# A change to a kernel

A Trainium2 kernel in raw Bass. Each change is traced through the code before it is run; then its result is given, and at the end why.

## The inputs

From the reference program:

~~~python
kernel_name = 'mk_adj_resnorm_d2_adj_r2_0dbd99'
~~~

The reference program's inputs, by name, type and shape:

~~~text
x: float32 [128, 128, 128]
adj: float32 [128, 128]
L0_gnn_Wg0: float32 [128, 128]
L0_gnn_bg0: float32 [128]
L0_gnn_Wg1: float32 [128, 128]
L0_gnn_bg1: float32 [128]
L0_gnn_Wih: float32 [4, 512, 128]
L0_gnn_Whh: float32 [4, 512, 128]
L0_gnn_bih: float32 [4, 512]
L0_gnn_bhh: float32 [4, 512]
L1_gnn_Wq: float32 [128, 128]
L1_gnn_bq: float32 [128]
L1_gnn_Wk: float32 [128, 128]
L1_gnn_bk: float32 [128]
L1_gnn_Wv: float32 [128, 128]
L1_gnn_bv: float32 [128]
L1_gnn_Wo: float32 [128, 128]
L1_gnn_bo: float32 [128]
L1_gnn_alpha: float32 []
L1_gnn_gamma: float32 []
~~~

## The kernel

This version passes the check below. Parts that the changes do not touch are left out, as marked.

~~~python
from contextlib import ExitStack
import concourse.bass as bass
from concourse import mybir
F32 = mybir.dt.float32
F32R = mybir.dt.float32r
ALU = mybir.AluOpType
ACT = mybir.ActivationFunctionType
AX = mybir.AxisListType
NB, T, D = 128, 128, 128
GB, QB = 16, 4
NG, NQ = NB // GB, GB // QB
QW = QB * T
GW = GB * T
MAX_SKIP = 4
EPS = 1e-5
MASKED = -1e30
SCALE = float(D) ** -0.5
GI, GF, GG, GO = range(4)
STEPS = ([(1, 0, 0), (4, 0, 0), (1, 1, 0), (4, 0, 1), (1, 2, 0), (4, 0, 2), (1, 3, 0), (4, 0, 3)]
         + [(2, c, s) for s in range(2) for c in range(2)]
         + [(3, c, s) for s in range(3) for c in range(2)])
NCHUNK = {1: 4, 2: 2, 3: 2, 4: 1}
NSTEP = len(STEPS)
FILL = [
# ... lines 25 to 43 left out
START = [
# ... lines 45 to 52 left out
DRAIN = [
# ... lines 54 to 72 left out
END = [
# ... lines 74 to 83 left out
LOOP_FIRST, LOOP_ROUNDS = 3, 2
def fill(it):
    return {-1: START, NG: DRAIN, NG + 1: END}.get(it, FILL)
def order(it):
    return [job for slot in fill(it) for job in slot]
EARLY, LATE = range(2)
ACT_PARTS = {"AGG1": [("hi", 0, LATE)], "PROJ1": [("hi", 1, EARLY)], "AGG2": [("hi", 0, LATE)],
# ... lines 91 to 94 left out
DVE_PARTS = {"AGG1": [("lo", 0, LATE)], "PROJ1": [("sum", 0, LATE), ("lo", 1, EARLY)],
# ... lines 96 to 99 left out
POOL_PARTS = {"AGG1": [("split", -3, LATE)], "LN1": [("norm", 0, LATE)], "KQ": [("prepare", 0, LATE)],
              "SCORE": [("norm", 1, LATE)], "OUT": [("norm", 0, LATE)]}
SP_PARTS = {"AGG1": [("load", -4, LATE)], "OUT": [("load", 1, LATE), ("store", 2, LATE)]}
def due(parts, it, k, when=LATE):
    found = []
    for later in range(3, -5, -1):
        step, wrap = (k - later) % NSTEP, -((k - later) // NSTEP)
        slots = fill(it - wrap if isinstance(it, int) else None)
        first = sum(len(slot) for slot in slots[:step])
        for n, (stage, _, _) in enumerate(slots[step]):
            found += [(first + n, wrap, part) for part, steps, at in parts.get(stage, [])
                      if steps == later and at == when]
    return found
def graph_resnorm_kernel(nc, x, adj, Wg0, bg0, Wg1, bg1, Wih, Whh, bih, bhh,
                         Wq, bq, Wk, bk, Wv, bv, Wo, bo, alpha, gamma, out):
    with ExitStack() as ctx:
        def sb(name, cols, dt=F32, rows=128):
            return ctx.enter_context(nc.sbuf_tensor(name, [rows, cols], dt))
        def sem(name):
            return ctx.enter_context(nc.semaphore(name))
        def quad(ap):
            return ap.rearrange("p (b t) -> p b t", b=QB)
        def spread(ap):
            return ap.unsqueeze(1).to_broadcast([128, QB, 128])
        gate_bank = [ctx.enter_context(nc.psum_tensor(f"gate_bank{i}", [128, 512], F32)) for i in range(4)]
        side_bank = [ctx.enter_context(nc.psum_tensor(f"side_bank{i}", [128, 512], F32)) for i in range(4)]
        ident = sb("ident", 128)
# ... lines 127 to 141 left out
        minus_half = sb("minus_half", 8)
# ... lines 143 to 145 left out
        neg_half = sb("neg_half", 4)
# ... lines 147 to 155 left out
        final = [sb(f"final{n}", GW) for n in range(2)]
# ... lines 157 to 160 left out
        x1 = sb("x1", GW)
        stats1 = sb("stats1", NQ * QB * 6)
        stats2 = sb("stats2", NQ * QB * 6)
        moments = sb("moments", 8 * 4)
        factors1 = sb("factors1", NQ * 2 * QB)
        factors2 = sb("factors2", NQ * 2 * QB)
# ... lines 167 to 178 left out
        refined = sb("refined", QW)
        refined_parts = [sb(f"refined_{h}", QW, F32R) for h in ("hi", "lo")]
        y2 = [sb(f"y2_{n}", QW) for n in range(NQ)]
        const_loaded = sem("const_loaded")
        lstm_loaded = sem("lstm_loaded")
        setup_pe = sem("setup_pe")
        weights_transposed = sem("weights_transposed")
        weights_hi = sem("weights_hi")
        weights_lo = sem("weights_lo")
        setup_dve = sem("setup_dve")
        setup_pool = sem("setup_pool")
        xg_loaded = [sem(f"xg_loaded{q}") for q in range(NQ)]
        x1_loaded = [sem(f"x1_loaded{q}") for q in range(NQ)]
        y2_stored = [sem(f"y2_stored{q}") for q in range(NQ)]
        gate_ready = [sem(f"gate_ready{i}") for i in range(4)]
# ... lines 194 to 210 left out
        y1_factors = sem("y1_factors")
        y2_factors = sem("y2_factors")
        x1_ready = sem("x1_ready")
# ... lines 214 to 222 left out
        y2_ready = sem("y2_ready")
        def f32(ap):
            return ap.bitcast(F32)
        def wait(eng, s, value):
            if not isinstance(value, int) or value > 0:
                eng.wait_ge(s, value)
        def nth(group, q):
            return group * NQ + (q + 1)
        def counted(it, f):
            if isinstance(it, int):
                return f(it)
            first = f(LOOP_FIRST)
            rate = f(LOOP_FIRST + 1) - first
            assert all(f(LOOP_FIRST + n) == first + n * rate for n in range(2 * LOOP_ROUNDS))
            return it * rate + (first - LOOP_FIRST * rate)
        def quad_stats(stats, q, b):
            at = (q * QB + b) * 6
            return stats[:, at:at + 6]
        def bat(ap, b):
            return ap[:, b * 128:(b + 1) * 128]
        def entry(job):
            it, _, place, wrap = job
            return order(it - wrap if isinstance(it, int) else None)[place]
        def group_of(job):
            it, _, _, wrap = job
            return it - (wrap + entry(job)[2])
        def parity_of(job):
            _, parity, _, wrap = job
            return (parity - wrap - entry(job)[2]) % 2
        def in_range(group):
            return not isinstance(group, int) or 0 <= group < NG
        def present(job):
            return in_range(group_of(job))
        def find(job, stage, q, groups_back=0):
            it, parity, _, wrap = job
            behind = wrap + entry(job)[2] + groups_back
            for w in range(-1, 4):
                jobs = order(it - w if isinstance(it, int) else None)
                if (stage, q, behind - w) in jobs:
                    return it, parity, jobs.index((stage, q, behind - w)), w
            return None
        def jobs_before(it, place):
            return sum(1 for t in range(-1, it + 1) for n, (_, _, lag) in enumerate(order(t))
                       if 0 <= t - lag < NG and (t < it or n < place))
        def turn(job):
            it, _, place, wrap = job
            bank = jobs_before((it if isinstance(it, int) else LOOP_FIRST) - wrap, place) % 4
            return bank, counted(it, lambda t: jobs_before(t - wrap, place) // 4)
        def products_done(eng, job):
            bank, before = turn(job)
            wait(eng, side_ready[bank], before + 1)
        def bank_read(eng, job):
            bank, before = turn(job)
            wait(eng, side_read[bank], before + 1)
        def step_group(it, k):
            return it - (STEPS[k][0] == 4)
        def has_step(it, k):
            return in_range(step_group(it, k))
        def steps_before(it, k, kind=lambda step: True):
            return counted(it, lambda t: sum(
                1 for u in range(0, t + 1) for n, step in enumerate(STEPS)
                if kind(step) and has_step(u, n) and (u < t or n < k)))
        def is_split(step):
            return step != (4, 0, 3)
        def splits_before(it, k):
            return steps_before(it, k, is_split)
        def gate_uses(it, gate, k):
            return steps_before(it, k, lambda step: gate != GF or step[2] > 0)
        def lane(p, chunk):
            return {1: 0, 4: 1}.get(p, chunk)
        def cell_of(p, chunk):
            return packed(cell[:, lane(p, chunk) * 512:(lane(p, chunk) + 1) * 512], p)
        def window(tile, p, chunk, s):
            nb = GB // NCHUNK[p]
            nw = T // p
            return tile[:, chunk * nb * T:(chunk + 1) * nb * T].rearrange(
                "h (b t) -> h b t", b=nb)[:, :, s:s + p * (nw - 1) + 1:p]
        def packed(tile, p):
            nb = GB // NCHUNK[p]
            nw = T // p
            return tile[:, 0:nb * nw].rearrange("h (b w) -> h b w", b=nb)
        def gate_tile(it, k, gate):
            turn_of = steps_before(it if isinstance(it, int) else LOOP_FIRST, k) % 2
            at = (turn_of * 4 + gate) * 512
            return gates[:, at:at + 512]
        def w_index(p, gate):
            return (p - 1) * 4 + gate
        raw_ih, raw_hh = final[1], x1
        raw = gates
        raw_at = {n: raw[:, i * 128:(i + 1) * 128] for i, n in enumerate(
            ("adj", "Wq", "Wk", "Wv", "Wo", "Wg0", "Wg1", "bg0", "bg1", "bo"))}
        transposed = raw[:, 1280:1792]
        adjT_f, wqT, wkT, wvT = (transposed[:, i * 128:(i + 1) * 128] for i in range(4))
        bq_wide = raw[:, 1792:1920]
# ... lines 317 to 324 left out
        row_sum, parent, keep, row_const = (columns[:, i:i + 1] for i in range(5, 9))
        bih_rows = raw[0:16, 2816:2944]
        bhh_rows = raw[0:16, 2944:3072]
        N_CONST = 15
        (PE_TRANSPOSED, PE_FOLDED, PE_SHIFTS, PE_MIXT, PE_OUTBIAS) = range(1, 6)
        PE_BIAS = 6
        LSTM_JOBS = [("ih", 1), ("ih", 2), ("hh", 2), ("ih", 3), ("hh", 3), ("ih", 4), ("hh", 4)]
        GATE_PARTS = [(0, 2, 0.5), (2, 3, 1.0), (3, 4, 0.5)]
        DVE_TRANSPOSED, DVE_WIDE = 1, 4
        def lstm_scale(kind, p, s):
            return s if kind == "ih" and p == 1 else 0.5 * s
        def lstm_dst(kind, p, half_index):
            w, base = (wih, (p - 1) * 4) if kind == "ih" else (whh, (p - 2) * 4)
            return w[half_index][:, base * 128:(base + 4) * 128]
        DVE_AP = 9
        DVE_MIXT = 10
        DVE_SHIFT_ROWS = 11
        DVE_BIAS_ROWS = 12
        SETUP_DVE = 35
        def weights_due(it, k):
            if isinstance(it, int) and (it, k) == (-1, 4):
                return [0]
            return [k] if isinstance(it, int) and it == 0 and 1 <= k < len(LSTM_JOBS) else []
        block = ctx.enter_context(nc.Block())
        def iterations(eng, body):
            for it in range(-1, LOOP_FIRST):
                body(it, it % 2)
            with eng.Fori(0, LOOP_ROUNDS) as pair:
                body(pair * 2 + LOOP_FIRST, LOOP_FIRST % 2)
                body(pair * 2 + (LOOP_FIRST + 1), (LOOP_FIRST + 1) % 2)
            for it in range(LOOP_FIRST + 2 * LOOP_ROUNDS, NG + 2 + 1):
                body(it, it % 2)
        x_quads = x.rearrange("(n b) t d -> n t b d", b=QB)
        out_quads = out.rearrange("(n b) t d -> n t b d", b=QB)
        @block.sync
        def _(sp):
            def load_const(dst, src):
                sp.dma_start(dst, src).then_inc(const_loaded, 16)
            with nc.allow_non_contiguous_dma(reason="bias columns, 4 bytes each"):
                load_const(raw_at["adj"], adj)
                for name, w in (("Wq", Wq), ("Wk", Wk), ("Wv", Wv), ("Wo", Wo), ("Wg0", Wg0), ("Wg1", Wg1)):
                    load_const(raw_at[name], w)
                for name, b in (("bg0", bg0), ("bg1", bg1), ("bo", bo)):
                    load_const(raw_at[name], b.rearrange("(a d) -> a d", a=1).to_broadcast([128, 128]))
                for col, b in ((bq_col, bq), (bk_col, bk), (bv_col, bv)):
                    load_const(col, b.rearrange("(d a) -> d a", a=1))
                for col, b in ((alpha_col, alpha), (gamma_col, gamma)):
                    load_const(col, b.rearrange("(a d) -> a d", a=1).to_broadcast([128, 1]))
                for q in range(NQ):
                    sp.dma_start(quad(xg[:, q * QW:(q + 1) * QW]), x_quads[q]).then_inc(xg_loaded[q], 16)
                sp.dma_start(raw_ih[:].rearrange("r (g h) -> r g h", g=16),
                             Wih.rearrange("p (g r) h -> r (p g) h", g=4)).then_inc(lstm_loaded, 16)
                sp.dma_start(raw_hh[:].rearrange("r (g h) -> r g h", g=16),
                             Whh.rearrange("p (g r) h -> r (p g) h", g=4)).then_inc(lstm_loaded, 16)
                sp.dma_start(bih_rows, bih.rearrange("p (g h) -> (p g) h", g=4)).then_inc(lstm_loaded, 16)
                sp.dma_start(bhh_rows, bhh.rearrange("p (g h) -> (p g) h", g=4)).then_inc(lstm_loaded, 16)
            def body(it, parity):
                for k in range(NSTEP):
                    if isinstance(it, int) and (it, k) == (0, 12):
                        sp.wait_ge(weights_lo, 3 * len(LSTM_JOBS))
                        for q in range(NQ):
                            sp.dma_start(quad(x1[:, q * QW:(q + 1) * QW]), x_quads[q]).then_inc(x1_loaded[q], 16)
                    for place, wrap, part in due(SP_PARTS, it, k):
                        job = (it, parity, place, wrap)
                        stage, q, _ = entry(job)
                        g = group_of(job)
                        cols = slice(q * QW, (q + 1) * QW)
                        if not present(job):
                            continue
                        if stage == "AGG1":
                            if isinstance(g, int) and g == 0:
                                continue
                            wait(sp, x_split, nth(g - 1, q))
                            sp.dma_start(quad(xg[:, cols]), x_quads[g * NQ + q]).then_inc(xg_loaded[q], 16)
                        elif part == "load":
                            if not in_range(g + 1):
                                continue
                            bank_read(sp, job)
                            sp.dma_start(quad(x1[:, cols]), x_quads[(g + 1) * NQ + q]).then_inc(x1_loaded[q], 16)
                        else:
                            wait(sp, y2_ready, nth(g, q))
                            sp.dma_start(out_quads[g * NQ + q], quad(y2[q][:])).then_inc(y2_stored[q], 16)
            iterations(sp, body)
            for q in range(NQ):
                sp.wait_ge(y2_stored[q], 16 * NG)
        @block.gpsimd
        def _(pool):
            pool.memset(minus_half[:], -0.5).then_inc(setup_pool, 1)
            pool.memset(one[:], 1.0).then_inc(setup_pool, 1)
            pool.memset(inv_d[:], 1.0 / D).then_inc(setup_pool, 1)
            pool.memset(eps[:], EPS).then_inc(setup_pool, 1)
            pool.memset(neg_half[:], -0.5).then_inc(setup_pool, 1)
            pool.memset(ident[:], 0.0).then_inc(setup_pool, 1)
            pool.wait_ge(setup_pool, 6)
            pool.affine_select(out=ident[:], in_=ident[:], compare_op=ALU.not_equal, fill=1.0,
                               base=0, pattern=[[-1, 128]], channel_multiplier=1).then_inc(setup_pool, 1)
            chain_length = 5
            norms = [0]
            def body(it, parity):
                if isinstance(it, int) and it == LOOP_FIRST + 2 * LOOP_ROUNDS:
                    norms[0] += (LOOP_ROUNDS - 1) * 2 * 2 * NQ
                def step(ins, n):
                    ins.then_inc(pool_step, 1)
                    done = norms[0] * chain_length + n
                    if not isinstance(it, int):
                        done = it * (2 * NQ * chain_length) + (done - (LOOP_FIRST + (parity != LOOP_FIRST % 2)) * 2 * NQ * chain_length)
                    pool.wait_ge(pool_step, done)
                def norm_factors(stats, q, factors, ready):
                    st = stats[:, q * QB * 6:(q + 1) * QB * 6].rearrange("p (b s) -> p b s", s=6)
                    m = moments[:].rearrange("p (k b) -> p k b", b=QB)
                    pair = moments[:, 0:8].rearrange("p (k b) -> p b k", b=QB)
                    tt = pool.tensor_tensor
                    tt(m[:, 4], st[:, :, 2], st[:, :, 5], ALU.add)
                    step(tt(pair, st[:, :, 1:5:3], minus_half[:].rearrange("p (b k) -> p b k", b=QB), ALU.mult), 1)
                    tt(m[:, 5], m[:, 4], inv_d[:], ALU.mult)
                    tt(m[:, 2], m[:, 0], m[:, 1], ALU.add)
                    step(tt(m[:, 3], m[:, 0], m[:, 1], ALU.subtract), 2)
                    tt(m[:, 4], m[:, 5], eps[:], ALU.add)
                    step(tt(m[:, 6], m[:, 3], m[:, 3], ALU.mult), 3)
                    step(tt(m[:, 7], m[:, 4], m[:, 6], ALU.add), 4)
                    step(tt(factors[:, q * 8:q * 8 + 4], m[:, 7], neg_half[:], ALU.pow), 5)
                    tt(factors[:, q * 8 + 4:q * 8 + 8], m[:, 2], factors[:, q * 8:q * 8 + 4],
                       ALU.mult).then_inc(ready, 1)
                    norms[0] += 1
                def split_x(job, q):
                    g = group_of(job)
                    n = q % 2
                    src = xg[:, q * QW:(q + 1) * QW]
                    wait(pool, xg_loaded[q], 16 * (g + 1))
                    before = find(job, "AGG1", (q - 2) % NQ, int(q < 2))
                    if before and present(before):
                        bank_read(pool, before)
                    pool.tensor_tensor(xs[n][0][:], src, one[:].to_broadcast([128, QW]), ALU.mult).then_inc(x_hi, 1)
                    wait(pool, x_hi, nth(g, q))
                    pool.tensor_tensor(xs[n][1][:], src, f32(xs[n][0][:]), ALU.subtract).then_inc(x_split, 1)
                for k in range(NSTEP):
                    for place, wrap, part in due(POOL_PARTS, it, k):
# ... lines 462 to 464 left out
                        if not present(job):
                            continue
                        if stage == "AGG1":
                            split_x(job, q)
                        elif stage == "LN1":
                            wait(pool, y1_stats, nth(g, q))
                            norm_factors(stats1, q, factors1, y1_factors)
                        elif stage == "KQ":
                            src = x1[:, q * QW:(q + 1) * QW]
                            wait(pool, x1_ready, nth(g, q))
                            wait(pool, row_ready, nth(g, q) - 1)
                            pool.tensor_tensor(quad(row_product[:]), quad(src), spread(query_row[:]),
                                               ALU.mult).then_inc(row_product_ready, 1)
                            wait(pool, y2_stored[q], 16 * g)
                            pool.tensor_tensor(quad(y2[q][:]), quad(src), spread(out_bias[:]),
                                               ALU.add).then_inc(y2_base, 1)
                        elif stage == "SCORE":
                            wait(pool, exp_inverse, nth(g, q))
                            pool.tensor_tensor(quad(prob[:]), quad(expo[:]),
                                               exp_inv[:].unsqueeze(2).to_broadcast([128, QB, 128]),
                                               ALU.mult).then_inc(prob_ready, 1)
                        else:
                            wait(pool, y2_stats, nth(g, q))
                            norm_factors(stats2, q, factors2, y2_factors)
            iterations(pool, body)
        @block.scalar
        def _(act):
            def copy(dst, src, **kw):
                return act.activation(dst, src, ACT.Copy, **kw)
            def split_weights(j):
                kind, p = LSTM_JOBS[j]
                act.wait_ge(weights_transposed, j + 1)
                for a, b, s in GATE_PARTS:
                    copy(lstm_dst(kind, p, 0)[:, a * 128:b * 128], gate_bank[GF][:, a * 128:b * 128],
                         scale=lstm_scale(kind, p, s)).then_inc(weights_hi, 1)
            def side_part(job, part):
                stage, q, _ = entry(job)
                bank = side_bank[turn(job)[0]][:]
                g = group_of(job)
                h2 = [tile[:, q * QW:(q + 1) * QW] for tile in state[parity_of(job)]]
                done = act_hi.get(stage)
                if stage in ("AGG1", "AGG2", "XT", "VAL", "PT"):
                    dst = {"AGG1": agg1, "AGG2": agg2, "XT": x1T[q % 2], "VAL": value[q % 2], "PT": probT}[stage]
                    products_done(act, job)
                    copy(dst[0][:], bank).then_inc(done, 1)
                elif stage in ("LN1", "OUT"):
                    tile, factors, known, ready = (
                        (x1[:, q * QW:(q + 1) * QW], factors1, y1_factors, x1_ready) if stage == "LN1"
                        else (y2[q], factors2, y2_factors, y2_ready))
                    wait(act, known, nth(g, q))
                    for b in range(QB):
                        at = q * 8 + b
                        ins = act.activation(bat(tile, b), bat(tile, b), ACT.Identity,
                                             scale=factors[:, at:at + 1], bias=factors[:, at + 4:at + 5])
                    ins.then_inc(ready, 1)
                elif stage == "KQ" and part == "shift":
                    wait(act, row_product_ready, nth(g, q))
                    for b in range(QB):
                        ins = copy(bat(row_product, b), bat(row_product, b),
                                   accum_out=row_shift[:, q * QB + b:q * QB + b + 1])
                    ins.then_inc(row_ready, 1)
                elif stage == "KQ":
                    products_done(act, job)
                    act.activation(query[0][:], bank, ACT.Identity, bias=key_bias[:, 0:1]).then_inc(done, 1)
                elif stage in ("PROJ1", "PROJ2"):
                    bank_read(act, job)
                    src, dst = (sum1[:], h1[0][:]) if stage == "PROJ1" else (sum2[:], h2[0])
                    act.activation(dst, src, ACT.Relu).then_inc(done, 1)
                elif part == "exp":
                    wait(act, score_max, nth(g, q))
                    for b in range(QB):
                        ins = act.activation(bat(expo, b), bat(score, b), ACT.Exp, bias=neg_max[:, b:b + 1],
                                             accum_out=exp_sum[:, b:b + 1])
                    ins.then_inc(exp_ready, 1)
                else:
                    bank_read(act, job)
                    copy(refined_parts[0][:], refined[:]).then_inc(done, 1)
            def side_parts(it, parity, k, when):
                for place, wrap, part in due(ACT_PARTS, it, k, when):
                    if present((it, parity, place, wrap)):
                        side_part((it, parity, place, wrap), part)
            def body(it, parity):
                for k, (p, c, s) in enumerate(STEPS):
                    if has_step(it, k):
                        for gate in (GI, GG, GF, GO):
                            if gate == GF and s == 0:
                                continue
                            wait(act, gate_ready[gate], gate_uses(it, gate, k) + 1)
                            act.activation(packed(gate_tile(it, k, gate), p), packed(gate_bank[gate], p), ACT.Tanh,
                                           bias=gate_bias[:, w_index(p, gate):w_index(p, gate) + 1]
                                           ).then_inc(gate_read[gate], 1)
                    side_parts(it, parity, k, EARLY)
                    if has_step(it, k):
                        wait(act, cell_ready, steps_before(it, k) + 1)
                        act.activation(packed(cell_tanh, p), cell_of(p, c), ACT.Tanh, scale=0.5
                                       ).then_inc(cell_tanh_ready, 1)
                    side_parts(it, parity, k, LATE)
                    for j in weights_due(it, k):
                        split_weights(j)
            iterations(act, body)
        @block.vector
        def _(dve):
            count = [0]
            def done(ins):
                count[0] += 1
                ins.then_inc(setup_dve, 1)
            def own():
                dve.wait_ge(setup_dve, count[0])
            ts, tt, stt, cp = dve.tensor_scalar, dve.tensor_tensor, dve.scalar_tensor_tensor, dve.tensor_copy
            dve.wait_ge(const_loaded, 16 * N_CONST)
            dve.wait_ge(setup_pe, PE_TRANSPOSED)
            done(cp(transposed, side_bank[0][:]))
            done(cp(bq_wide, bq_col.to_broadcast([128, 128])))
# ... lines 578 to 625 left out
            done(ts(mask_bias[:], mask_bias[:], row_const, None, ALU.add))
            dve.wait_ge(setup_pe, PE_OUTBIAS)
            done(cp(out_bias[:], gate_bank[0][:, 0:128]))
            dve.wait_ge(setup_pe, PE_BIAS)
            done(ts(gate_bias[:], gate_bank[1][:, 0:16], 0.5, None, ALU.mult))
            own()
            done(cp(gate_bias[:, 2:16:4], gate_bank[1][:, 2:16:4]))
            assert count[0] == SETUP_DVE, count[0]
            def split_weights(j):
                kind, p = LSTM_JOBS[j]
                dve.wait_ge(weights_hi, 3 * (j + 1))
                for a, b, s in GATE_PARTS:
                    cols = slice(a * 128, b * 128)
                    stt(out=lstm_dst(kind, p, 1)[:, cols], in0=gate_bank[GF][:, cols],
                        scalar=lstm_scale(kind, p, s), in1=f32(lstm_dst(kind, p, 0)[:, cols]),
                        op0=ALU.mult, op1=ALU.subtract).then_inc(weights_lo, 1)
            def side_part(job, part):
                stage, q, _ = entry(job)
                number, _ = turn(job)
                bank = side_bank[number][:]
                read = side_read[number]
                g = group_of(job)
                h2 = [tile[:, q * QW:(q + 1) * QW] for tile in state[parity_of(job)]]
                if stage in ("AGG1", "AGG2", "XT", "VAL", "PT"):
                    dst = {"AGG1": agg1, "AGG2": agg2, "XT": x1T[q % 2], "VAL": value[q % 2], "PT": probT}[stage]
                    wait(dve, act_hi[stage], nth(g, q))
                    tt(dst[1][:], bank, f32(dst[0][:]), ALU.subtract).then_inc(read, 1)
                elif stage == "KQ":
                    wait(dve, act_hi[stage], nth(g, q))
                    stt(out=query[1][:], in0=bank, scalar=key_bias[:, 0:1], in1=f32(query[0][:]),
                        op0=ALU.add, op1=ALU.subtract).then_inc(read, 1)
                elif stage in ("PROJ1", "PROJ2"):
                    total, const = (sum1, bias1) if stage == "PROJ1" else (sum2, bias2)
                    if part == "sum":
                        if isinstance(g, int) and g == 0:
                            wait(dve, h1_split if stage == "PROJ1" else h2_split, nth(g, q) - 1)
                        products_done(dve, job)
                        tt(quad(total[:]), quad(bank), spread(const[:]), ALU.add).then_inc(read, 1)
# ... lines 664 to 720 left out
            def new_hidden(it, k, parity):
                p, c, s = STEPS[k]
                to = packed(gate_tile(it, k, GO), p)
                parity = (parity - (p == 4)) % 2
                kept = s == p - 1
                full = window(final[parity], p, c, s) if kept else packed(fresh, p)
                count = steps_before(it, k) + 1
                wait(dve, gate_read[GO], gate_uses(it, GO, k) + 1)
                wait(dve, cell_tanh_ready, count)
                stt(out=full, in0=to, scalar=1.0, in1=packed(cell_tanh, p), op0=ALU.add, op1=ALU.mult
                    ).then_inc(h_full, 1)
                if not is_split((p, c, s)):
                    return
                hi, lo = ((window(t, p, c, s) for t in state[parity]) if kept
                          else (packed(t, p) for t in hidden[lane(p, c)]))
                wait(dve, h_full, count)
                cp(hi, full).then_inc(h_hi, 1)
                wait(dve, h_hi, splits_before(it, k) + 1)
                tt(lo, full, f32(hi), ALU.subtract).then_inc(h_split, 1)
            def side_parts(it, parity, k, when):
                for place, wrap, part in due(DVE_PARTS, it, k, when):
                    if present((it, parity, place, wrap)):
                        side_part((it, parity, place, wrap), part)
            def body(it, parity):
                for k in range(NSTEP):
                    if has_step(it, k):
                        new_cell(it, k)
                    side_parts(it, parity, k, EARLY)
                    if has_step(it, k):
                        new_hidden(it, k, parity)
                    side_parts(it, parity, k, LATE)
                    for j in weights_due(it, k):
                        split_weights(j)
            iterations(dve, body)
        @block.tensor
        def _(pe):
            def mm(dst, lhsT, rhs, start, stop):
                return nc.tensor.matmul(dst, lhsT, rhs, start=start, stop=stop)
            pe.wait_ge(const_loaded, 16 * N_CONST)
            pe.wait_ge(setup_pool, 7)
            for i, name in enumerate(("adj", "Wq", "Wk", "Wv")):
                ins = nc.tensor.transpose(bat(side_bank[0], i), raw_at[name], ident[:])
            ins.then_inc(setup_pe, 1)
            pe.wait_ge(setup_dve, DVE_WIDE)
            mm(side_bank[3][:, 128:256], bk_wide, wqT, True, True)
            mm(side_bank[1][:, 0:128], adjT_f, raw_at["bg0"], True, True)
            mm(side_bank[1][:, 128:256], raw_at["bg1"], adjT_f, True, True)
            mm(side_bank[1][:, 256:384], wqT, wkT, True, True)
            mm(side_bank[1][:, 384:512], wvT, raw_at["Wo"], True, True).then_inc(setup_pe, 1)
            mm(side_bank[2][:, 0:128], bv_wide, raw_at["Wo"], True, True)
            mm(side_bank[2][:, 128:129], wkT, bq_col, True, True)
            mm(side_bank[2][:, 130:131], bq_wide, bk_col, True, True).then_inc(setup_pe, 1)
            pe.wait_ge(setup_dve, DVE_AP)
            nc.tensor.transpose(side_bank[3][:, 0:128], mixing, ident[:]).then_inc(setup_pe, 1)
            pe.wait_ge(setup_dve, DVE_SHIFT_ROWS)
            mm(gate_bank[0][:, 0:128], mixT_f, shift_rows, True, True).then_inc(setup_pe, 1)
            pe.wait_ge(setup_dve, DVE_BIAS_ROWS)
            nc.tensor.transpose(gate_bank[1][:, 0:16], bih_rows, ident[0:16, 0:16]).then_inc(setup_pe, 1)
            pe.wait_ge(setup_dve, SETUP_DVE)
            def transpose_weights(j):
                kind, p = LSTM_JOBS[j]
                if j > 0:
                    pe.wait_ge(weights_lo, 3 * j)
                src = raw_ih if kind == "ih" else raw_hh
                for gate in range(4):
                    ins = nc.tensor.transpose(bat(gate_bank[GF], gate), bat(src, w_index(p, gate)), ident[:])
                ins.then_inc(weights_transposed, 1)
            def three(dst, a, b, start, stop):
                mm(dst, a[0], b[0], start, False)
                mm(dst, a[0], b[1], False, False)
                return mm(dst, a[1], b[0], False, stop)
            def both(pair, cut):
                return [cut(t) for t in pair]
            def side_job(job):
                stage, q, _ = entry(job)
                number, before = turn(job)
                bank = side_bank[number]
                g = group_of(job)
                wait(pe, side_read[number], before)
                def per_batch(a, b_of):
                    for i in range(QB):
                        ins = three(bat(bank, i), both(a, lambda t: bat(t, i)), b_of(i), True, True)
                    return ins
                if stage == "AGG1":
                    wait(pe, x_split, nth(g, q))
                    ins = per_batch(xs[q % 2], lambda i: both(adjT, lambda t: t[:]))
                elif stage == "PROJ1":
                    bank_read(pe, find(job, "AGG1", q))
                    ins = per_batch(agg1, lambda i: both(wg0, lambda t: t[:]))
                elif stage == "AGG2":
                    wait(pe, h1_split, nth(g, q))
                    ins = per_batch(h1, lambda i: both(adjT, lambda t: t[:]))
                elif stage == "PROJ2":
                    bank_read(pe, find(job, "AGG2", q))
                    ins = three(bank[:], both(wg1, lambda t: t[:]), both(agg2, lambda t: t[:]), True, True)
                elif stage == "LN1":
                    wait(pe, h_full, steps_before(g + 1, STEPS.index((4, 0, 3))) + 1)
                    for i in range(QB):
                        ins = nc.tensor.transpose(bat(bank, i), bat(final[parity_of(job)], q * QB + i), ident[:])
                elif stage == "XT":
                    wait(pe, x1_ready, nth(g, q))
                    for i in range(QB):
                        ins = nc.tensor.transpose(bat(bank, i), bat(x1, q * QB + i), ident[:])
                elif stage == "KQ":
                    bank_read(pe, find(job, "XT", q))
                    ins = three(bank[:], both(kq, lambda t: t[:]), both(x1T[q % 2], lambda t: t[:]), True, True)
                elif stage == "VAL":
                    ins = per_batch(x1T[q % 2], lambda i: both(vo, lambda t: t[:]))
                elif stage == "SCORE":
                    bank_read(pe, find(job, "KQ", q))
                    ins = per_batch(query, lambda i: both(x1T[q % 2], lambda t: bat(t, i)))
                elif stage == "PT":
                    wait(pe, prob_ready, nth(g, q))
                    for i in range(QB):
                        ins = nc.tensor.transpose(bat(bank, i), bat(prob, i), ident[:])
                elif stage == "PV":
                    needed = {turn(ref)[0]: ref for ref in sorted(
                        (find(job, "PT", q), find(job, "VAL", q)), key=lambda ref: (-ref[3], ref[2]))}
                    for at, ref in needed.items():
                        if at != number:
                            bank_read(pe, ref)
                    ins = per_batch(probT, lambda i: both(value[q % 2], lambda t: bat(t, i)))
                else:
                    wait(pe, refined_split, nth(g, q))
                    ins = three(bank[:], both(mixT, lambda t: t[:]), both(refined_parts, lambda t: t[:]), True, True)
                ins.then_inc(side_ready[number], 1)
            def lstm_step(it, k, parity):
                p, c, s = STEPS[k]
                used = [g for g in (GI, GG, GF, GO) if g != GF or s > 0]
                own_state = state[(parity - (p == 4)) % 2]
                if isinstance(it, int) and step_group(it, k) == 0:
                    kind = "ih" if s == 0 else "hh"
                    pe.wait_ge(weights_lo, 3 * (LSTM_JOBS.index((kind, p)) + 1))
                if p == 1:
                    wait(pe, h2_split, nth(it, c))
                elif p == 4:
                    wait(pe, h_split, splits_before(it, 0))
                else:
                    end = (1, 2 * c + 1, 0) if p == 2 else (2, c, 1)
                    wait(pe, h_split, splits_before(it, STEPS.index(end)) + 1)
                inputs = both(own_state, lambda t: window(t, p, c, s))
                for gate in used:
                    at = w_index(p, gate)
                    wait(pe, gate_read[gate], gate_uses(it, gate, k))
                    ins = three(packed(gate_bank[gate], p), both(wih, lambda t: bat(t, at)), inputs, True, s == 0)
                    if s == 0:
                        ins.then_inc(gate_ready[gate], 1)
                if s > 0:
                    wait(pe, h_split, splits_before(it, STEPS.index((p, c, s - 1))) + 1)
                    for gate in used:
                        at = (p - 2) * 4 + gate
                        three(packed(gate_bank[gate], p), both(whh, lambda t: bat(t, at)),
                              both(hidden[lane(p, c)], lambda t: packed(t, p)), False, True).then_inc(gate_ready[gate], 1)
            def body(it, parity):
                for k in range(NSTEP):
                    if has_step(it, k):
                        lstm_step(it, k, parity)
                    slots = fill(it if isinstance(it, int) else None)
                    first = sum(len(slot) for slot in slots[:k])
                    for place in range(first, first + len(slots[k])):
                        if present((it, parity, place, 0)):
                            side_job((it, parity, place, 0))
                    for j in weights_due(it, k):
                        transpose_weights(j)
            iterations(pe, body)
_INS = ['x', 'adj', 'L0_gnn_Wg0', 'L0_gnn_bg0', 'L0_gnn_Wg1', 'L0_gnn_bg1', 'L0_gnn_Wih', 'L0_gnn_Whh',
        'L0_gnn_bih', 'L0_gnn_bhh', 'L1_gnn_Wq', 'L1_gnn_bq', 'L1_gnn_Wk', 'L1_gnn_bk', 'L1_gnn_Wv',
        'L1_gnn_bv', 'L1_gnn_Wo', 'L1_gnn_bo', 'L1_gnn_alpha', 'L1_gnn_gamma']
def kernel(**inputs):
    import numpy as _np
# ... lines 891 to 895 left out
    for name in _INS:
        a = _np.ascontiguousarray(inputs[name]).reshape(_np.shape(inputs[name]) or (1,))
        arrays[f"in_{name}_dram"] = a
        args.append(nc.dram_tensor(f"in_{name}_dram", a.shape, _mybir.dt.from_np(a.dtype), kind="ExternalInput").ap())
    args.append(nc.dram_tensor("out_0_dram", (NB, T, D), F32, kind="ExternalOutput").ap())
# ... lines 901 to 904 left out
~~~

## The check

Each version is built for the chip and then run in the instruction-level simulator with its race detector on. The run must end, and the outputs must be finite and agree with the reference within bounds. A version can fail by a data race, a semaphore race, a deadlock, NaN or inf, wrong values, a read of memory that it has not written, or a refusal by the build. The simulator fills memory that was never written with NaN and refuses most reads of bytes that still belong to an earlier tile.

## Change 1, to the kernel above

~~~diff
--- before.py
+++ after.py
@@ -182,9 +182,7 @@
         const_loaded = sem("const_loaded")
         lstm_loaded = sem("lstm_loaded")
         setup_pe = sem("setup_pe")
-        weights_transposed = sem("weights_transposed")
-        weights_hi = sem("weights_hi")
-        weights_lo = sem("weights_lo")
+        setup_act = sem("setup_act")
         setup_dve = sem("setup_dve")
         setup_pool = sem("setup_pool")
         xg_loaded = [sem(f"xg_loaded{q}") for q in range(NQ)]
@@ -253,6 +251,9 @@
             return not isinstance(group, int) or 0 <= group < NG
         def present(job):
             return in_range(group_of(job))
+        def scalar_applies(job):
+            it, _, _, wrap = job
+            return isinstance(it, int) and it - wrap >= NG
         def find(job, stage, q, groups_back=0):
             it, parity, _, wrap = job
             behind = wrap + entry(job)[2] + groups_back
@@ -307,7 +308,7 @@
             return gates[:, at:at + 512]
         def w_index(p, gate):
             return (p - 1) * 4 + gate
-        raw_ih, raw_hh = final[1], x1
+        raw_ih, raw_hh = final
         raw = gates
         raw_at = {n: raw[:, i * 128:(i + 1) * 128] for i, n in enumerate(
             ("adj", "Wq", "Wk", "Wv", "Wo", "Wg0", "Wg1", "bg0", "bg1", "bo"))}
@@ -328,7 +329,8 @@
         N_CONST = 15
         (PE_TRANSPOSED, PE_FOLDED, PE_SHIFTS, PE_MIXT, PE_OUTBIAS) = range(1, 6)
         PE_BIAS = 6
-        LSTM_JOBS = [("ih", 1), ("ih", 2), ("hh", 2), ("ih", 3), ("hh", 3), ("ih", 4), ("hh", 4)]
+        PE_LSTM = 7
+        LSTM_JOBS = [("ih", 1), ("ih", 2), ("ih", 3), ("ih", 4), ("hh", 2), ("hh", 3), ("hh", 4)]
         GATE_PARTS = [(0, 2, 0.5), (2, 3, 1.0), (3, 4, 0.5)]
         DVE_TRANSPOSED, DVE_WIDE = 1, 4
         def lstm_scale(kind, p, s):
@@ -340,11 +342,7 @@
         DVE_MIXT = 10
         DVE_SHIFT_ROWS = 11
         DVE_BIAS_ROWS = 12
-        SETUP_DVE = 35
-        def weights_due(it, k):
-            if isinstance(it, int) and (it, k) == (-1, 4):
-                return [0]
-            return [k] if isinstance(it, int) and it == 0 and 1 <= k < len(LSTM_JOBS) else []
+        SETUP_DVE = 35 + 3 * len(LSTM_JOBS)
         block = ctx.enter_context(nc.Block())
         def iterations(eng, body):
             for it in range(-1, LOOP_FIRST):
@@ -378,12 +376,10 @@
                              Whh.rearrange("p (g r) h -> r (p g) h", g=4)).then_inc(lstm_loaded, 16)
                 sp.dma_start(bih_rows, bih.rearrange("p (g h) -> (p g) h", g=4)).then_inc(lstm_loaded, 16)
                 sp.dma_start(bhh_rows, bhh.rearrange("p (g h) -> (p g) h", g=4)).then_inc(lstm_loaded, 16)
+                for q in range(NQ):
+                    sp.dma_start(quad(x1[:, q * QW:(q + 1) * QW]), x_quads[q]).then_inc(x1_loaded[q], 16)
             def body(it, parity):
                 for k in range(NSTEP):
-                    if isinstance(it, int) and (it, k) == (0, 12):
-                        sp.wait_ge(weights_lo, 3 * len(LSTM_JOBS))
-                        for q in range(NQ):
-                            sp.dma_start(quad(x1[:, q * QW:(q + 1) * QW]), x_quads[q]).then_inc(x1_loaded[q], 16)
                     for place, wrap, part in due(SP_PARTS, it, k):
                         job = (it, parity, place, wrap)
                         stage, q, _ = entry(job)
@@ -418,34 +414,42 @@
             pool.wait_ge(setup_pool, 6)
             pool.affine_select(out=ident[:], in_=ident[:], compare_op=ALU.not_equal, fill=1.0,
                                base=0, pattern=[[-1, 128]], channel_multiplier=1).then_inc(setup_pool, 1)
-            chain_length = 5
-            norms = [0]
+            chain = [0]
+            chain_per_iteration = 2 * NQ * 6
             def body(it, parity):
                 if isinstance(it, int) and it == LOOP_FIRST + 2 * LOOP_ROUNDS:
-                    norms[0] += (LOOP_ROUNDS - 1) * 2 * 2 * NQ
-                def step(ins, n):
+                    chain[0] += (LOOP_ROUNDS - 1) * 2 * chain_per_iteration
+                def step(ins):
                     ins.then_inc(pool_step, 1)
-                    done = norms[0] * chain_length + n
+                    chain[0] += 1
+                    done = chain[0]
                     if not isinstance(it, int):
-                        done = it * (2 * NQ * chain_length) + (done - (LOOP_FIRST + (parity != LOOP_FIRST % 2)) * 2 * NQ * chain_length)
+                        first = LOOP_FIRST + (parity != LOOP_FIRST % 2)
+                        done = it * chain_per_iteration + (done - first * chain_per_iteration)
                     pool.wait_ge(pool_step, done)
-                def norm_factors(stats, q, factors, ready):
+                def normalise(job, stats, factors, known, tile, ready):
+                    q = entry(job)[1]
+                    factors = factors[:, q * 8:q * 8 + 8]
                     st = stats[:, q * QB * 6:(q + 1) * QB * 6].rearrange("p (b s) -> p b s", s=6)
                     m = moments[:].rearrange("p (k b) -> p k b", b=QB)
                     pair = moments[:, 0:8].rearrange("p (k b) -> p b k", b=QB)
                     tt = pool.tensor_tensor
                     tt(m[:, 4], st[:, :, 2], st[:, :, 5], ALU.add)
-                    step(tt(pair, st[:, :, 1:5:3], minus_half[:].rearrange("p (b k) -> p b k", b=QB), ALU.mult), 1)
+                    step(tt(pair, st[:, :, 1:5:3], minus_half[:].rearrange("p (b k) -> p b k", b=QB), ALU.mult))
                     tt(m[:, 5], m[:, 4], inv_d[:], ALU.mult)
                     tt(m[:, 2], m[:, 0], m[:, 1], ALU.add)
-                    step(tt(m[:, 3], m[:, 0], m[:, 1], ALU.subtract), 2)
+                    step(tt(m[:, 3], m[:, 0], m[:, 1], ALU.subtract))
                     tt(m[:, 4], m[:, 5], eps[:], ALU.add)
-                    step(tt(m[:, 6], m[:, 3], m[:, 3], ALU.mult), 3)
-                    step(tt(m[:, 7], m[:, 4], m[:, 6], ALU.add), 4)
-                    step(tt(factors[:, q * 8:q * 8 + 4], m[:, 7], neg_half[:], ALU.pow), 5)
-                    tt(factors[:, q * 8 + 4:q * 8 + 8], m[:, 2], factors[:, q * 8:q * 8 + 4],
-                       ALU.mult).then_inc(ready, 1)
-                    norms[0] += 1
+                    step(tt(m[:, 6], m[:, 3], m[:, 3], ALU.mult))
+                    step(tt(m[:, 7], m[:, 4], m[:, 6], ALU.add))
+                    rstd = factors[:, 0:4]
+                    step(tt(rstd, m[:, 7], neg_half[:], ALU.pow))
+                    if scalar_applies(job):
+                        tt(factors[:, 4:8], m[:, 2], rstd, ALU.mult).then_inc(known, 1)
+                    else:
+                        step(tt(quad(tile), quad(tile), m[:, 2].unsqueeze(2).to_broadcast([128, QB, 128]), ALU.add))
+                        tt(quad(tile), quad(tile), rstd.unsqueeze(2).to_broadcast([128, QB, 128]),
+                           ALU.mult).then_inc(ready, 1)
                 def split_x(job, q):
                     g = group_of(job)
                     n = q % 2
@@ -468,7 +472,7 @@
                             split_x(job, q)
                         elif stage == "LN1":
                             wait(pool, y1_stats, nth(g, q))
-                            norm_factors(stats1, q, factors1, y1_factors)
+                            normalise(job, stats1, factors1, y1_factors, x1[:, q * QW:(q + 1) * QW], x1_ready)
                         elif stage == "KQ":
                             src = x1[:, q * QW:(q + 1) * QW]
                             wait(pool, x1_ready, nth(g, q))
@@ -485,18 +489,17 @@
                                                ALU.mult).then_inc(prob_ready, 1)
                         else:
                             wait(pool, y2_stats, nth(g, q))
-                            norm_factors(stats2, q, factors2, y2_factors)
+                            normalise(job, stats2, factors2, y2_factors, y2[q][:], y2_ready)
             iterations(pool, body)
         @block.scalar
         def _(act):
             def copy(dst, src, **kw):
                 return act.activation(dst, src, ACT.Copy, **kw)
-            def split_weights(j):
-                kind, p = LSTM_JOBS[j]
-                act.wait_ge(weights_transposed, j + 1)
+            for j, (kind, p) in enumerate(LSTM_JOBS):
+                act.wait_ge(setup_pe, PE_LSTM + j)
                 for a, b, s in GATE_PARTS:
-                    copy(lstm_dst(kind, p, 0)[:, a * 128:b * 128], gate_bank[GF][:, a * 128:b * 128],
-                         scale=lstm_scale(kind, p, s)).then_inc(weights_hi, 1)
+                    copy(lstm_dst(kind, p, 0)[:, a * 128:b * 128], side_bank[j % 4][:, a * 128:b * 128],
+                         scale=lstm_scale(kind, p, s)).then_inc(setup_act, 1)
             def side_part(job, part):
                 stage, q, _ = entry(job)
                 bank = side_bank[turn(job)[0]][:]
@@ -508,6 +511,8 @@
                     products_done(act, job)
                     copy(dst[0][:], bank).then_inc(done, 1)
                 elif stage in ("LN1", "OUT"):
+                    if not scalar_applies(job):
+                        return
                     tile, factors, known, ready = (
                         (x1[:, q * QW:(q + 1) * QW], factors1, y1_factors, x1_ready) if stage == "LN1"
                         else (y2[q], factors2, y2_factors, y2_ready))
@@ -559,8 +564,6 @@
                         act.activation(packed(cell_tanh, p), cell_of(p, c), ACT.Tanh, scale=0.5
                                        ).then_inc(cell_tanh_ready, 1)
                     side_parts(it, parity, k, LATE)
-                    for j in weights_due(it, k):
-                        split_weights(j)
             iterations(act, body)
         @block.vector
         def _(dve):
@@ -630,15 +633,16 @@
             done(ts(gate_bias[:], gate_bank[1][:, 0:16], 0.5, None, ALU.mult))
             own()
             done(cp(gate_bias[:, 2:16:4], gate_bank[1][:, 2:16:4]))
+            for j, (kind, p) in enumerate(LSTM_JOBS):
+                for n, (a, b, s) in enumerate(GATE_PARTS):
+                    dve.wait_ge(setup_act, 3 * j + n + 1)
+                    if n == 0:
+                        dve.wait_ge(setup_act, 3 * (j + 1))
+                    cols = slice(a * 128, b * 128)
+                    done(stt(out=lstm_dst(kind, p, 1)[:, cols], in0=side_bank[j % 4][:, cols],
+                             scalar=lstm_scale(kind, p, s), in1=f32(lstm_dst(kind, p, 0)[:, cols]),
+                             op0=ALU.mult, op1=ALU.subtract))
             assert count[0] == SETUP_DVE, count[0]
-            def split_weights(j):
-                kind, p = LSTM_JOBS[j]
-                dve.wait_ge(weights_hi, 3 * (j + 1))
-                for a, b, s in GATE_PARTS:
-                    cols = slice(a * 128, b * 128)
-                    stt(out=lstm_dst(kind, p, 1)[:, cols], in0=gate_bank[GF][:, cols],
-                        scalar=lstm_scale(kind, p, s), in1=f32(lstm_dst(kind, p, 0)[:, cols]),
-                        op0=ALU.mult, op1=ALU.subtract).then_inc(weights_lo, 1)
             def side_part(job, part):
                 stage, q, _ = entry(job)
                 number, _ = turn(job)
@@ -749,8 +753,6 @@
                     if has_step(it, k):
                         new_hidden(it, k, parity)
                     side_parts(it, parity, k, LATE)
-                    for j in weights_due(it, k):
-                        split_weights(j)
             iterations(dve, body)
         @block.tensor
         def _(pe):
@@ -776,15 +778,15 @@
             mm(gate_bank[0][:, 0:128], mixT_f, shift_rows, True, True).then_inc(setup_pe, 1)
             pe.wait_ge(setup_dve, DVE_BIAS_ROWS)
             nc.tensor.transpose(gate_bank[1][:, 0:16], bih_rows, ident[0:16, 0:16]).then_inc(setup_pe, 1)
-            pe.wait_ge(setup_dve, SETUP_DVE)
-            def transpose_weights(j):
-                kind, p = LSTM_JOBS[j]
-                if j > 0:
-                    pe.wait_ge(weights_lo, 3 * j)
+            pe.wait_ge(setup_dve, SETUP_DVE - 3 * len(LSTM_JOBS))
+            for j, (kind, p) in enumerate(LSTM_JOBS):
+                if j >= 4:
+                    pe.wait_ge(setup_dve, SETUP_DVE - 3 * (len(LSTM_JOBS) - j + 3))
                 src = raw_ih if kind == "ih" else raw_hh
                 for gate in range(4):
-                    ins = nc.tensor.transpose(bat(gate_bank[GF], gate), bat(src, w_index(p, gate)), ident[:])
-                ins.then_inc(weights_transposed, 1)
+                    ins = nc.tensor.transpose(bat(side_bank[j % 4], gate), bat(src, w_index(p, gate)), ident[:])
+                ins.then_inc(setup_pe, 1)
+            pe.wait_ge(setup_dve, SETUP_DVE)
             def three(dst, a, b, start, stop):
                 mm(dst, a[0], b[0], start, False)
                 mm(dst, a[0], b[1], False, False)
@@ -848,9 +850,6 @@
                 p, c, s = STEPS[k]
                 used = [g for g in (GI, GG, GF, GO) if g != GF or s > 0]
                 own_state = state[(parity - (p == 4)) % 2]
-                if isinstance(it, int) and step_group(it, k) == 0:
-                    kind = "ih" if s == 0 else "hh"
-                    pe.wait_ge(weights_lo, 3 * (LSTM_JOBS.index((kind, p)) + 1))
                 if p == 1:
                     wait(pe, h2_split, nth(it, c))
                 elif p == 4:
@@ -880,8 +879,6 @@
                     for place in range(first, first + len(slots[k])):
                         if present((it, parity, place, 0)):
                             side_job((it, parity, place, 0))
-                    for j in weights_due(it, k):
-                        transpose_weights(j)
             iterations(pe, body)
 _INS = ['x', 'adj', 'L0_gnn_Wg0', 'L0_gnn_bg0', 'L0_gnn_Wg1', 'L0_gnn_bg1', 'L0_gnn_Wih', 'L0_gnn_Whh',
         'L0_gnn_bih', 'L0_gnn_bhh', 'L1_gnn_Wq', 'L1_gnn_bq', 'L1_gnn_Wk', 'L1_gnn_bk', 'L1_gnn_Wv',
~~~

### Trace

1. Hunks in order.
- Semaphores: `weights_transposed`, `weights_hi`, `weights_lo` go; `setup_act` comes.
- `scalar_applies(job)`: true for integer `it` with `it - wrap >= NG`.
- `raw_ih, raw_hh = final`: the raw weights sit in final[0] and final[1], no longer in final[1] and x1.
- `PE_LSTM = 7`, `LSTM_JOBS` reordered, `SETUP_DVE` = 35 + 21 = 56, `weights_due` removed.
- SP: the first x1 load moves into setup, without the `weights_lo` wait.
- Pool: `normalise` replaces `norm_factors`. It applies the norm in place on x1 or y2 and increments `ready`, or writes factors and increments `known`. The `pool_step` count is rewritten.
- ACT: weight split moves to setup from side_bank[j % 4]; LN1/OUT returns early unless `scalar_applies`.
- DVE: low halves of the split move to setup.
- PE: weight transposes move to setup; the `weights_lo` waits go.

2. Setup weights, PE side. `setup_pe` has six earlier increments, so job j brings it to 7 + j, which is what ACT waits for (`PE_LSTM + j`). PE starts after `setup_dve` >= 56 - 21 = 35, the old setup total. For j = 4 the wait is 56 - 3*(7-4+3) = 38, which is job 0 fully split by DVE; j = 5 gives 41, j = 6 gives 44. Bank j % 4 is therefore free before it is rewritten.

3. Setup weights, readers. Could ACT and DVE collide in one PSUM bank? The Trainium skill's PSUM page says two engines in the same bank and quadrant collide, reads included. At n = 0 DVE waits `setup_act` >= 3*(j+1), so ACT has left bank j before DVE enters. ACT then works on bank (j+1) % 4. PE comes back to bank j only after the DVE increments of step 2. Closed by `dve.wait_ge(setup_act, 3 * (j + 1))`.

4. Use of the split weights. PE waits `setup_dve` >= 56 before the body. DVE gets there only after the ACT halves, so both halves of `wih` and `whh` are ordered before `lstm_step`. The removed `weights_lo` waits in `lstm_step` are covered by this one. Each `LSTM_JOBS` entry names its source and scale as well as its destination (`lstm_dst(kind, p, ...)`) by the same `kind, p`, so reordering is harmless.

5. raw in `final`. `new_hidden` writes final[parity] on DVE, after DVE's setup, hence after every transpose was complete (PE to ACT to DVE). x1 no longer holds raw data, so its early DMA overwrites nothing shown; its `x1_loaded` count stays one per group. The waits on `lstm_loaded` and the readers of x1_loaded lie in left-out DVE lines; nothing printed conflicts.

6. Pool arithmetic. `pair` holds -0.5 times the even and odd means, so m[:,2] is -mean. The new path computes (tile + m2), waits, then multiplies by rstd, which agrees with the ACT form rstd*x + (-mean*rstd). Operands are SBUF, legal for Pool. m[:,2] precedes the m[:,3] step and its wait, and several more waits separate it from its read.

7. Pool step count. The direct path has steps pair, m3, m6, m7, rstd, add: six; the scalar path has five. `chain_per_iteration` = 2*4*6 = 48. The loop covers it = 3..6 (LOOP_ROUNDS = 2), where `scalar_applies` is false because `it` is not an integer, so 48 per iteration holds. Two traced bodies add 96; at it = 7 the correction adds (2-1)*2*48 = 96, total 192 for four iterations. In the loop, `it*48 + chain[0] - first*48` with first = 3 or 4 matches. The scalar iterations add real counts. Closed.

8. Does Pool agree with ACT about which jobs are scalar? `it - wrap` is the iteration in which PE issues the stage, the same for every engine's part. Pool's LN1 and OUT parts have offset 0. ACT's offsets are in left-out lines; `present` plus `it - wrap >= 8` needs an integer it of at least 8 for any nonnegative offset. The choice is consistent.

9. Counts on the handoff semaphores. x1_ready and y2_ready still get one increment per quad, from Pool or ACT. What of `known`? Pool's only increment is now conditional:
`if scalar_applies(job): tt(factors[:, 4:8], m[:, 2], rstd, ALU.mult).then_inc(known, 1)`.
ACT's unchanged wait is
`wait(act, known, nth(g, q))`, with `nth` = `group * NQ + (q + 1)`.
Before the change every quad of every group incremented `known`, so the absolute count fitted. Now groups normalised directly add nothing.

10. Is the scalar path ever reached? PE's LN1 waits `h_full` for step (4,0,3) at iteration g + 1. For g = 7 that step runs at it = 8, since `step_group` is it - 1. PE cannot issue LN1 for group 7 before it = 8, so `it - wrap >= 8` holds for all four of its quads, and for its OUT jobs after them.

11. Numbers for group 7. For q = 0 ACT waits y1_factors >= 7*4 + 1 = 29, and up to 32 for q = 3. Increments come only from LN1 jobs at it 8 and later: four for group 7, plus those of any group lagging into iteration 8. Could the lag fill the gap? Reaching 29 needs about 28 quads of groups 0..6 postponed to iteration 8 or later, yet the x1 reload for group g + 1 follows OUT of group g, and the loop runs LN1 and OUT for every group at a steady 4 per iteration (the 48 of step 7). That is impossible. y2_factors has the same mismatch. The left-out DVE lines cannot supply the difference, because `norm_factors` alone made the old total exactly one per quad.

12. Consequence. ACT stops at the first scalar LN1 quad. x1_ready for it never comes, so PE stops at XT, `wait(pe, x1_ready, nth(g, q))`, and Pool at KQ. y2_ready for group 7 is never complete, and SP stays in its final `y2_stored` wait for 16*8. No engine can release `known`.

13. Other places. Could a race be reported earlier? x1 in place on Pool follows y1_stats, as ACT's former write did, and PE's read waits x1_ready. For y2, SP's store waits y2_ready and Pool's next base waits `y2_stored`. Mixed incrementers of x1_ready (Pool, then ACT) never meet, since ACT never passes its wait. Factor columns are per quad, and the last multiply is followed by many Pool waits before reuse.

14. Weighing. The setup rework and the step count hold; the early x1 load shows no conflict. The `known` count does not hold: increments number only the scalar quads while the wait is counted over all groups. It fails on every schedule, at the tail of the run. The forecast is a hang, with ACT on y1_factors (29 wanted, a handful available).

Verdict before the run: it deadlocks (chance of passing: 3 in 100).

### Result

The version deadlocked.

~~~text
DeadlockException: Deadlock detected!
simulate(): machine quiescent with 28 timeline(s) still parked — deadlock:
  core 0 I-11558: parked on SemWait { wait: SyncWait { sync_type: semaphore, id: 131, ant_name: Some("side_read1"), wait_mode: sem_ge_imm, wait_value: Some(84), wait_reg: None }, receive_overhead_ns: 29 }
  core 0 I-1573: parked on SemWait { wait: SyncWait { sync_type: semaphore, id: 164, ant_name: Some("exp_inverse"), wait_mode: sem_ge_imm, wait_value: Some(26), wait_reg: None }, receive_overhead_ns: 35 }
  core 0 I-3521: parked on SemWait { wait: SyncWait { sync_type: semaphore, id: 156, ant_name: Some("y1_factors"), wait_mode: sem_ge_imm, wait_value: Some(28), wait_reg: None }, receive_overhead_ns: 8 }
[cut]
~~~

## Trying a fix

Step 9 found it. The message's y1_factors wait asks 28, hence group 6, q 3, one quad before step 11's 29. Side_read1 at 84 and exp_inverse at 26 likely follow. The shared ACT wait must count issued scalar jobs per stage, which mends y2_factors too.

~~~diff
--- before.py
+++ after.py
@@ -255,4 +255,10 @@
             it, _, _, wrap = job
             return isinstance(it, int) and it - wrap >= NG
+        def scalar_turn(job):
+            it, _, place, wrap = job
+            stage = entry(job)[0]
+            issued = it - wrap
+            return sum(1 for t in range(NG, issued + 1) for n, (other, _, lag) in enumerate(order(t))
+                       if other == stage and 0 <= t - lag < NG and (t < issued or n <= place))
         def find(job, stage, q, groups_back=0):
             it, parity, _, wrap = job
@@ -517,5 +523,5 @@
                         (x1[:, q * QW:(q + 1) * QW], factors1, y1_factors, x1_ready) if stage == "LN1"
                         else (y2[q], factors2, y2_factors, y2_ready))
-                    wait(act, known, nth(g, q))
+                    wait(act, known, scalar_turn(job))
                     for b in range(QB):
                         at = q * 8 + b
~~~

Pool takes LN1 and OUT at offset 0, in place order, so its n-th scalar increment for a stage matches the n-th job that `scalar_turn` counts, whatever the lags. The direct path gains no instruction. The remaining risk is the tail, never run so far: `x1_ready` and `y2_ready` pass from Pool increments to ACT increments. Pool's queue order before `known` should order these, so a pass is likely. Chance of passing: 88 in 100.

The patched version passed the check.

The pass confirms that the count over scalar jobs fits Pool's increments of `known`, and that the tail, with Pool's increments of `x1_ready` and `y2_ready` followed by ACT's, runs without a reported race; the patched version was not run on a chip. The patch cures the fault and gives up no overlap and no part of the change. The shared line `wait(act, known, scalar_turn(job))` also mends the `y2_factors` wait, and no other printed place needs mending.

## Why change 1 failed

The rule comes from the code: a `wait_ge` passes only if enough increments exist, so an absolute count fits only while every job it numbers adds one. In the passing kernel every quad's `norm_factors` did, and `nth` fitted there. By the code a chip would hang too, since nothing else printed raises the semaphore (not run).

The trace in hindsight. The forecast was right, and step 9 decided it by setting Pool's conditional increment against ACT's absolute wait.

Steps 11 and 14 start too late: "ACT waits y1_factors >= 7*4 + 1 = 29" and "29 wanted". Scalar jobs begin before group 7, with the last quad of group 6.

Step 12's "Pool at KQ" does not fit the message: the printed wait on `exp_inverse` is the one in SCORE. Its "SP stays in its final `y2_stored` wait" is false by the code: SP stops earlier, in its body, at the latest at `wait(sp, y2_ready, nth(g, q))` for a missing `y2_ready`, and possibly at the `bank_read(sp, job)` of a load before that. Its "PE stops at XT" on `x1_ready` is not shown either: a wait on `side_read1` is of a kind that PE and SP both make.

Step 11's lag argument rested on left-out tables. The patched version keeps the setup rework and the step count and passed, which bears out steps 2 to 7.

To carry over. When a change makes a semaphore's increment conditional, recount every absolute wait on that semaphore against the increments that remain, starting with the first job that still waits on it.
